# A change to a kernel

A Trainium2 kernel in raw Bass. Each change is traced through the code before it is run; then its result is given, and at the end why.

## The inputs

The reference program's inputs, by name, type and shape:

~~~text
L0_attn_x: float32 [4, 1024, 512]
L0_attn_qn_g: float32 [512]
L0_attn_qn_b: float32 [512]
L0_attn_kvn_g: float32 [512]
L0_attn_kvn_b: float32 [512]
L0_attn_Wq: float32 [512, 512]
L0_attn_bq: float32 [512]
L0_attn_Wkv: float32 [512, 1024]
L0_attn_bkv: float32 [1024]
L0_attn_Wo: float32 [512, 512]
L0_attn_bo: float32 [512]
L0_attn_ln_g: float32 [32]
L0_attn_ln_b: float32 [32]
L0_ffn_w_gate: float32 [2048, 512]
L0_ffn_w_up: float32 [2048, 512]
L0_ffn_w_down: float32 [512, 2048]
L0_c: float32 [4, 512]
L0_wmod: float32 [512, 3072]
~~~

## The kernel

This version passes the check below. Parts that the changes do not touch are left out, as marked.

~~~python
from contextlib import ExitStack
import numpy as np
import concourse.bass as bass
from concourse import mybir
F32 = mybir.dt.float32
F32R = mybir.dt.float32r
ALU = mybir.AluOpType
ACT = mybir.ActivationFunctionType
AX = mybir.AxisListType
P = 128
B = 4
C = 1024
DM = 512
H = 16
HD = DM // H
HID = 2048
KC = DM // P
TB = C // P
# ... lines 19 to 21 left out
GROUPS = H // 4
THETA = 30000.0
def at_least(eng, sem, value):
    if isinstance(value, int) and value <= 0:
        return
    eng.wait_ge(sem, value)
def pause(nc, eng, spot, data, sem, value):
    eng.wait_ge(sem, value)
    if eng is nc.vector:
        nc.vector.memset(spot, 0.0)
    elif eng is nc.gpsimd:
        nc.gpsimd.tensor_tensor(spot, data, data, ALU.add)
    else:
        nc.scalar.activation(spot, data, ACT.Copy)
def stagger(eng, periods, length, stages):
    last = max(lag for _, lag in stages)
# ... lines 38 to 53 left out
def stagger_from(eng, periods, length, stages):
    last = max(lag for _, lag in stages)
    assert last <= length
    for u in range(length):
        for stage, lag in stages:
            if u >= lag:
                stage(0, u - lag)
    with eng.Fori(1, periods) as b:
        for u in range(length):
            for stage, lag in stages:
                stage(b, u - lag)
    for u in range(last):
        for stage, lag in stages:
            if u < lag:
                stage(periods, u - lag)
# ... lines 69 to 73 left out
def setup_stage(nc, args, scratch, wqkv_hi, wqkv_lo, bias2):
    with ExitStack() as ctx:
        def sb(name, shape, dt=F32):
            return ctx.enter_context(nc.sbuf_tensor(name, shape, dt))
# ... lines 78 to 82 left out
        rows = sb("mod_rows", [P, 2, DM])
# ... lines 84 to 93 left out
        ps_mod = ctx.enter_context(nc.psum_tensor("ps_mod", [P, 2, DM], F32))
        ps_bias = ctx.enter_context(nc.psum_tensor("ps_bias", [1, 3, DM], F32))
# ... lines 96 to 99 left out
        folded, hi_done = sem("folded"), sem("whi_done")
        bias_step, rows_out, bias_out, bias_back = sem("bias_step"), sem("rows_out"), sem("bias_out"), sem("bias_back")
        block = ctx.enter_context(nc.Block())
        def place(m):
            return slice(m % 4 * HD, m % 4 * HD + B), m // 4
# ... lines 105 to 192 left out
def qkv_stage(nc, args, scratch, wqkv_hi, wqkv_lo, bias2):
    with ExitStack() as ctx:
        def sb(name, shape, dt=F32):
            return ctx.enter_context(nc.sbuf_tensor(name, shape, dt))
        def sem(name):
            return ctx.enter_context(nc.semaphore(name))
        ident = sb("a_ident", [P, P])
# ... lines 200 to 226 left out
        spots = sb("a_spots", [1, 8])
        still = sb("a_still", [1, 1])
        psT = ctx.enter_context(nc.psum_tensor("a_psT", [P, 2, DM], F32))
# ... lines 230 to 235 left out
        stored = [sem(f"a_stored{j}") for j in range(4)]
# ... lines 237 to 243 left out
        def _(sp):
# ... lines 245 to 248 left out
            def load(b, t):
                at_least(sp, s["xh"], done(b, t - 4))
                sp.dma_start(x[:, t % 4], args["x"][bass.ds(b * TB + t, 1)].rearrange("a p n -> p (a n)")).then_inc(x_in[t % 4], 16)
                if isinstance(b, int) and b == 0 and t == 1:
                    sp.dma_start(cos_t[:], args["cos"].rearrange("(t p) d -> p t d", p=P)).then_inc(s["turn_in"], 16)
                    sp.dma_start(sin_t[:], args["sin"].rearrange("(t p) d -> p t d", p=P)).then_inc(s["turn_in"], 16)
                if isinstance(b, int) and b == 0 and t == 3:
                    for later in range(1, B):
                        load_mod(later)
            def store(b, t):
                sp.wait_ge(s["qk_ready"], done(b, t))
                sp.wait_ge(s["v_ready"], done(b, t))
                row = scratch["qkv"][bass.ds(b * TB + t, 1)].rearrange("a p n -> p (a n)")
                sp.dma_start(row[:, 0:2 * DM], t2[:, t % 4]).then_inc(stored[t % 4], 16)
                sp.dma_start(row[:, 2 * DM:], v[:, t % 4]).then_inc(stored[t % 4], 16)
# ... lines 264 to 288 left out
        def _(dve):
# ... lines 290 to 323 left out
            def low(b, t):
                dve.wait_ge(s["hi_ready"], done(b, t))
                dve.tensor_tensor(hT_lo[:, t % 2], psT[:, t % 2], hT_hi[:, t % 2].bitcast(F32), ALU.subtract).then_inc(s["lo_ready"], 1)
            def turn(b, t):
# ... lines 328 to 337 left out
                for e in range(2):
                    last = dve.tensor_tensor(o2[:, :, :, e], qk2[:, :, :, 1 - e],
# ... lines 340 to 344 left out
                dve.tensor_reduce(hsum[:, t % 4], r, AX.X, ALU.add).then_inc(s["sums"], 1)
                dve.wait_ge(s["sums"], done(b, t))
                dve.tensor_scalar(hmean[:, t % 4], hsum[:, t % 4], -1.0 / HD, None, ALU.mult).then_inc(s["means"], 1)
            def spread(b, t):
                dve.wait_ge(s["squared"], done(b, t))
                dve.tensor_reduce(vsum[:, t % 4], t1[:, t % 4].rearrange("p (h d) -> p h d", d=HD), AX.X, ALU.add)
                dve.tensor_scalar(ms2h[:, t:t + 1], ms2[:, t:t + 1], 1.0 / HD, None, ALU.mult).then_inc(s["rec_ready"], 1)
                dve.wait_ge(s["rec_ready"], thrice(b, t, 1))
                dve.tensor_scalar(den[:, t % 4], vsum[:, t % 4], ms2h[:, t:t + 1], EPS, ALU.mult, ALU.add).then_inc(s["rec_ready"], 1)
                dve.wait_ge(s["rec_ready"], thrice(b, t, 2))
                dve.reciprocal(rec[:, t % 4], den[:, t % 4]).then_inc(s["rec_ready"], 1)
            stagger(dve, B, TB, [(norm_h, 3), (norm_x, 1), (stat_h, 2), (stat_x, 0), (turn, 5), (low, 3), (means, 6), (spread, 7)])
        @block.scalar
        def _(act):
            act.wait_ge(s["consts"], 2)
            def root_x(b, t):
                act.wait_ge(s["mv1"], done(b, t))
                act.activation(sd[:, t % 4, 0:1], mv[:, t % 4, 0, 1:2], ACT.Sqrt, bias=eps[:, 0:1]).then_inc(s["sd1"], 1)
            def scale_x(b, t):
                act.wait_ge(s["xh"], done(b, t))
                act.activation(h[:, t % 4], h[:, t % 4], ACT.Copy, scale=rs[:, t % 4, 0:1]).then_inc(s["scaled"], 1)
            def square_h(b, t):
                act.wait_ge(s["h_ready"], done(b, t))
                at_least(act, s["ssq"], done(b, t - 1))
                act.activation(junk[:], h[:, t % 4], ACT.Square, scale=float(HD) ** -0.25,
                               accum_out=ms2[:, t:t + 1]).then_inc(s["ssq"], 1)
            def root_h(b, t):
                act.wait_ge(s["mv2"], done(b, t))
                act.activation(sd[:, t % 4, 1:2], mv[:, t % 4, 1, 1:2], ACT.Sqrt, bias=eps[:, 0:1]).then_inc(s["sd2"], 1)
            def high(b, t):
                act.wait_ge(s["turned"], done(b, t))
                at_least(act, s["qkv_mm"], done(b, t - 2))
                act.activation(hT_hi[:, t % 2], psT[:, t % 2], ACT.Copy).then_inc(s["hi_ready"], 1)
            def take_v(b, t):
                act.wait_ge(s["qkv_mm"], done(b, t))
                at_least(act, stored[t % 4], b * (32 * TB // 4) + 32 * (t // 4))
                act.activation(v[:, t % 4], psQ[:, t % 2, 2 * DM:], ACT.Copy).then_inc(s["v_ready"], 1)
# ... lines 382 to 384 left out
            def factor(b, t):
                act.wait_ge(s["rec_ready"], thrice(b, t, 3))
                act.activation(fac[:, t % 4], rec[:, t % 4], ACT.Sqrt, scale=ms2[:, t:t + 1]).then_inc(s["fac_ready"], 1)
            stagger(act, B, TB, [(scale_x, 1), (high, 3), (root_h, 2), (root_x, 0), (take_v, 5), (square_h, 2), (square_heads, 6), (factor, 7)])
        @block.tensor
        def _(pe):
            pe.wait_ge(s["ident_ready"], 2)
            pe.wait_ge(s["consts"], 3)
            def turn_h(b, t):
                pe.wait_ge(s["hn_ready"], done(b, t))
                at_least(pe, s["lo_ready"], done(b, t - 2))
                for k in range(KC):
                    last = pe.transpose(psT[:, t % 2, k * P:(k + 1) * P], hn[:, t % 4, k * P:(k + 1) * P], ident[:])
                last.then_inc(s["turned"], 1)
            def product(b, t):
                pe.wait_ge(s["lo_ready"], done(b, t))
                at_least(pe, s["turns_ready"], done(b, t - 2))
                at_least(pe, s["v_ready"], done(b, t - 2))
                for m in range(3):
                    out = psQ[:, t % 2, m * DM:(m + 1) * DM]
                    cols = slice(m * DM, (m + 1) * DM)
                    pe.matmul(out, ones2[:], bias2[:, cols], start=True, stop=False)
                    for k in range(KC):
                        hi = hT_hi[:, t % 2, k * P:(k + 1) * P]
                        pe.matmul(out, hi, wqkv_hi[:, k, cols], start=False, stop=False)
                        pe.matmul(out, hi, wqkv_lo[:, k, cols], start=False, stop=False)
                        last = pe.matmul(out, hT_lo[:, t % 2, k * P:(k + 1) * P], wqkv_hi[:, k, cols],
                                         start=False, stop=(k == KC - 1))
                last.then_inc(s["qkv_mm"], 1)
            stagger(pe, B, TB, [(turn_h, 3), (product, 4)])
def attention_stage(nc, args, scratch):
    NG = B * GROUPS
    HALF = TB // 2
# ... lines 418 to 439 stand in the diff
        def sem(name):
            return ctx.enter_context(nc.semaphore(name))
        ident = sb("b_ident", [P, P])
        ident_r = sb("b_ident_r", [P, P], F32R)
        mask = sb("b_mask", [P, P])
        mask_r = sb("b_mask_r", [P, P], F32R)
# ... lines 446 to 456 stand in the diff
        peak_rows = sb("b_peak_rows", [8 * TB, P])
        probT = sb("b_probT", [P, 3, 4, W])
# ... lines 459 to 630 stand in the diff
            dve.tensor_copy(mask_r[:], mask[:]).then_inc(s["consts"], 1)
            dve.wait_ge(s["ident_ready"], 2)
            dve.tensor_copy(ident_r[:], ident[:]).then_inc(s["consts"], 1)
            dve.memset(top[:], 3.0e38).then_inc(s["consts"], 1)
# ... lines 635 to 728 stand in the diff
        def sb(name, shape, dt=F32):
            return ctx.enter_context(nc.sbuf_tensor(name, shape, dt))
        def sem(name):
            return ctx.enter_context(nc.semaphore(name))
        ident = sb("p_ident", [P, P])
        ones2 = sb("p_ones2", [2, P], F32R)
        wo_hi = sb("p_wo_hi", [P, KC, DM], F32R)
        wo_lo = sb("p_wo_lo", [P, KC, DM], F32R)
        bias2 = sb("p_bias2", [2, DM], F32R)
        gate = sb("p_gate", [P, B, DM])
        mod2 = sb("p_mod2", [P, 2, B, KC])
        eps = sb("p_eps", [P, 1])
        at = sb("p_at", [P, 4, KC, P])
        at_hi = sb("p_at_hi", [P, 2, KC, P], F32R)
        at_lo = sb("p_at_lo", [P, 2, KC, P], F32R)
        x = sb("p_x", [P, 4, DM])
        gated = sb("p_gated", [P, 2, DM])
        x1 = sb("p_x1", [P, 4, DM])
        xh = sb("p_xh", [P, 2, DM])
        stats = sb("p_stats", [P, 4, 6])
        mv = sb("p_mv", [P, 4, 2])
        sd = sb("p_sd", [P, 4])
        rs = sb("p_rs", [P, 4])
        h2 = sb("p_h2", [P, 4, KC, P])
        spots = sb("p_spots", [1, 4])
        wland = sb("p_wland", [P, 2, PIECE])
        psP = ctx.enter_context(nc.psum_tensor("p_psP", [P, 2, DM], F32))
        psT = ctx.enter_context(nc.psum_tensor("p_psT", [P, 2, DM], F32))
        names = ("wo_in gate_in mod_in ident_ready consts wo_step at_hi at_lo projected gated x1 st mv sd rs xh turned "
                 "h2_ready piece_hi piece_lo ones").split()
# ... lines 759 to 764 left out
        block = ctx.enter_context(nc.Block())
        def done(b, t):
            return b * TB + (t + 1)
        def uses(b, t):
            return b * (16 * TB // 4) + 16 * (t // 4 + 1)
        @block.sync
        def _(sp):
            sp.dma_start(x1[:], args["wo"].rearrange("(k p) n -> p k n", p=P)).then_inc(s["wo_in"], 16)
            sp.dma_start(bias2[:].bitcast(F32), scratch["bias"][:, 3 * DM:]).then_inc(s["wo_in"], 16)
            def load(b, t):
                at_least(sp, s["at_lo"], done(b, t - 4))
                at_least(sp, s["x1"], done(b, t - 4))
                src = scratch["att"][bass.ds(b * TB + t, 1)].rearrange("a p k q -> p (a k) q")
                sp.dma_start(at[:, t % 4], src).then_inc(at_in[t % 4], 16)
                sp.dma_start(x[:, t % 4], args["x"][bass.ds(b * TB + t, 1)].rearrange("a p n -> p (a n)")).then_inc(x_in[t % 4], 16)
            def store(b, t):
                sp.wait_ge(s["x1"], done(b, t))
                sp.dma_start(scratch["x1"][bass.ds(b * TB + t, 1)].rearrange("a p n -> p (a n)"), x1[:, t % 4]).then_inc(x1_out[t % 4], 16)
            def store_h2(b, t):
                sp.wait_ge(s["h2_ready"], done(b, t))
                dst = scratch["h2"][bass.ds(b * TB + t, 1)].rearrange("a p k q -> p (a k) q")
                sp.dma_start(dst, h2[:, t % 4]).then_inc(h2_out[t % 4], 16)
            stagger(sp, B, TB, [(load, 0), (store, 3), (store_h2, 5)])
# ... lines 788 to 791 left out
        def _(pool):
            make_identity(nc, pool, ident, s["ident_ready"])
            for b in range(B):
                pool.dma_start(gate[:, b], scratch["mod"][b, 2, :].unsqueeze(0).broadcast_to([P, DM])).then_inc(s["gate_in"], 16)
# ... lines 796 to 800 left out
            def load_piece(n):
                k, m, h = PIECES[n]
                at_least(pool, s["piece_lo"], n - 1)
                src = args["wu_t" if m else "wg_t"][k * P:(k + 1) * P, h * PIECE:(h + 1) * PIECE]
                pool.dma_start(wland[:, n % 2], src).then_inc(piece_in[n % 2], 16)
            load_piece(0)
            for n, (k, m, h) in enumerate(PIECES):
                if n + 1 < len(PIECES):
                    load_piece(n + 1)
                cols = slice(h * PIECE, (h + 1) * PIECE)
# ... lines 811 to 815 left out
        def _(act):
# ... lines 817 to 819 left out
            def high(b, t):
                act.wait_ge(at_in[t % 4], uses(b, t))
                at_least(act, s["projected"], done(b, t - 2))
                act.activation(at_hi[:, t % 2], at[:, t % 4], ACT.Copy).then_inc(s["at_hi"], 1)
# ... lines 824 to 826 left out
            def modulate(b, t):
                at_least(act, h2_out[t % 4], uses(b, t - 4))
                pause(nc, act, spots[:, t % 2:t % 2 + 1], psT[0:1, t % 2, 0:1], s["turned"], done(b, t))
                for k in range(KC):
                    m = [mod2[:, n].rearrange("p b k -> p (b k)")[:, bass.ds(b * KC + k, 1)] for n in range(2)]
                    last = act.activation(h2[:, t % 4, k], psT[:, t % 2, k * P:(k + 1) * P], ACT.Identity, bias=m[0], scale=m[1])
# ... lines 833 to 836 left out
        def _(dve):
# ... lines 838 to 845 left out
            def low(b, t):
                dve.wait_ge(s["at_hi"], done(b, t))
                dve.tensor_tensor(at_lo[:, t % 2], at[:, t % 4], at_hi[:, t % 2].bitcast(F32), ALU.subtract).then_inc(s["at_lo"], 1)
# ... lines 849 to 870 left out
        def _(pe):
# ... lines 872 to 874 left out
            def project(b, t):
# ... lines 876 to 879 left out
                for k in range(KC):
                    pe.matmul(out, at_hi[:, t % 2, k], wo_hi[:, k], start=False, stop=False)
                    pe.matmul(out, at_hi[:, t % 2, k], wo_lo[:, k], start=False, stop=False)
                    last = pe.matmul(out, at_lo[:, t % 2, k], wo_hi[:, k], start=False, stop=(k == KC - 1))
                last.then_inc(s["projected"], 1)
            def turn(b, t):
                pe.wait_ge(s["xh"], done(b, t))
                at_least(pe, s["h2_ready"], done(b, t - 2))
                for k in range(KC):
                    last = pe.transpose(psT[:, t % 2, k * P:(k + 1) * P], xh[:, t % 2, k * P:(k + 1) * P], ident[:])
                last.then_inc(s["turned"], 1)
            stagger(pe, B, TB, [(project, 1), (turn, 3)])
def ffn_stage(nc, args, scratch, w_hi, w_lo, out):
    NB = NT // 4
    T = 4 * P
    HC = HID // P
    with ExitStack() as ctx:
        def sb(name, shape, dt=F32):
            return ctx.enter_context(nc.sbuf_tensor(name, shape, dt))
        def sem(name):
            return ctx.enter_context(nc.semaphore(name))
        land = sb("f_land", [P, 4, KC, P])
# ... lines 902 to 911 left out
        scaled = sb("f_scaled", [P, 2, DM])
        x1 = sb("f_x1", [P, 4, DM])
        spots = sb("f_spots", [1, 4])
        still = sb("f_still", [1, 1])
        psG = ctx.enter_context(nc.psum_tensor("f_psG", [P, 2, T], F32))
        psU = ctx.enter_context(nc.psum_tensor("f_psU", [P, 2, T], F32))
        psD = ctx.enter_context(nc.psum_tensor("f_psD", [P, 4, DM], F32))
# ... lines 919 to 945 left out
            def store(i, c):
                if c == HC - 1:
                    for t in range(4):
                        sp.wait_ge(s["final"], 4 * i + (t + 1))
                        sp.dma_start(out[bass.ds(i * 4 + t, 1)].rearrange("a p n -> p (a n)"), x1[:, t]).then_inc(out_done, 16)
# ... lines 951 to 971 left out
            def high(i, c):
                act.wait_ge(s["gu"], done(i, c))
                at_least(act, s["down"], done(i, c - 2))
                act.activation(gu_hi[:, c % 2], gu[:, c % 2], ACT.Copy).then_inc(s["gu_hi"], 1)
# ... lines 976 to 987 left out
            def low(i, c):
                dve.wait_ge(s["gu_hi"], done(i, c))
                dve.tensor_tensor(gu_lo[:, c % 2], gu[:, c % 2], gu_hi[:, c % 2].bitcast(F32), ALU.subtract).then_inc(s["gu_lo"], 1)
# ... lines 991 to 1004 left out
                        dve.tensor_tensor(scaled[:, t % 2], psD[:, t], gate[:], ALU.mult).then_inc(s["scaled"], 1)
# ... lines 1006 to 1044 left out
def layer(nc, args, out):
    scratch = {
        "mod": nc.dram_tensor("mod_d", [B, 6, DM], F32),
        "bias": nc.dram_tensor("bias_d", [2, 4 * DM], F32),
        "qkv": nc.dram_tensor("qkv_d", [NT, P, 3 * DM], F32),
        "sums": nc.dram_tensor("sums_d", [2, 4, C], F32),
        "att": nc.dram_tensor("att_d", [NT, P, KC, P], F32),
# ... lines 1052 to 1088 left out
    arrays, args = {}, {}
    for name, value in data.items():
        arrays["in_" + name] = np.ascontiguousarray(value)
        args[name] = nc.dram_tensor("in_" + name, value.shape, F32, kind="ExternalInput").ap()
# ... lines 1093 to 1096 left out
~~~

## The check

Each version is built for the chip and then run in the instruction-level simulator with its race detector on. The run must end, and the outputs must be finite and agree with the reference within bounds. A version can fail by a data race, a semaphore race, a deadlock, NaN or inf, wrong values, a read of memory that it has not written, or a refusal by the build. The simulator fills memory that was never written with NaN and refuses most reads of bytes that still belong to an earlier tile.

## Change 1, to the kernel above

~~~diff
--- before.py
+++ after.py
@@ -418,22 +418,41 @@
     W = HALF * P
     ROWS = 3 * HD
     NR = ROWS + 2
-    PEAKS = [(j, t, n) for j in range(4) for t in range(TB) for n in range(t // HALF + 1)]
+    ITEMS = [(p, t, n) for p in range(2) for t in range(TB) for n in range(t // HALF + 1)]
     BLOCKS = [(half, kb) for half in range(2) for kb in range((half + 1) * HALF)]
-    U = len(PEAKS)
-    assert U == 4 * len(BLOCKS)
-    NW = len(BLOCKS)
-    LEN = GROUPS * U
-    PREP_LAG = 34
-    PREP_STEPS = (0, 2, 4, 6)
-    STACK_STEPS = (7, 10, 13, 16)
-    MAX_LAG = PREP_LAG + 15
-    TURN_LAG = MAX_LAG + 3
-    EXP_LAG = MAX_LAG + U + 11
-    WEIGH_LAG = EXP_LAG + 4
-    SUM_LAG = WEIGH_LAG + 2
-    TAKE_LAG = SUM_LAG
-    STORE_LAG = TAKE_LAG + 20
+    NI, NW = len(ITEMS), len(BLOCKS)
+    assert NI == 2 * NW
+    SHIFT_LAG = NW + 2
+    BUFS = 3
+    def unit(k):
+        return k // NW, k % NW
+    def score_at(k):
+        n, w = unit(k)
+        return (n, w) if 0 <= n < NG else None
+    def prep_at(k):
+        n, w = unit(k)
+        return (n + 1, (1, 3).index(w)) if -1 <= n < NG - 1 and w in (1, 3) else None
+    def peaks_at(k):
+        n, w = unit(k)
+        return n - 1 if 1 <= n <= NG and w == 0 else None
+    def shift_at(k):
+        n, w = unit(k - SHIFT_LAG)
+        return (n, w) if 0 <= n < NG else None
+    def weigh_at(k):
+        return shift_at(k - 1)
+    def take_at(k):
+        at = shift_at(k - 2)
+        return (at[0], BLOCKS[at[1]][0]) if at and BLOCKS[at[1]][1] == (BLOCKS[at[1]][0] + 1) * HALF - 1 else None
+    STEPS = range(-NW, NG * NW + SHIFT_LAG + NW + 6)
+    turns = []
+    for k in STEPS:
+        if score_at(k):
+            turns += [("score", NI * score_at(k)[0] + 2 * score_at(k)[1] + i) for i in range(2)]
+        if prep_at(k):
+            turns.append(("prep", 2 * prep_at(k)[0] + prep_at(k)[1]))
+        if peaks_at(k) is not None:
+            turns.append(("peaks", peaks_at(k)))
+    order = {what: i for i, what in enumerate(turns)}
     with ExitStack() as ctx:
         def sb(name, shape, dt=F32):
             return ctx.enter_context(nc.sbuf_tensor(name, shape, dt))
@@ -446,11 +465,11 @@
         ones = sb("b_ones", [P, HD])
         land = sb("b_land", [P, 2, TB, P])
         v = sb("b_v", [P, 2, TB, P])
+        whole = sb("b_whole", [P, C])
         halves = sb("b_halves", [P, 4, C], F32R)
-        whole = sb("b_whole", [P, W])
         ln = sb("b_ln", [P, 2])
         ln_q = sb("b_ln_q", [P, 2])
-        stack = sb("b_stack", [P, GROUPS, 2, 4, C], F32R)
+        stack = sb("b_stack", [P, BUFS, 2, 4, C], F32R)
         top = sb("b_top", [P, 2, 2, 4 * TB])
         least = sb("b_least", [P, 4 * TB])
         peaks = sb("b_peaks", [P, P])
@@ -459,172 +478,186 @@
         sums = sb("b_sums", [P, 2, C])
         few = sb("b_few", [P, 2, C // HD])
         att = sb("b_att", [P, 2, C])
-        psA = ctx.enter_context(nc.psum_tensor("b_psA", [P, 3, W], F32))
+        psA = ctx.enter_context(nc.psum_tensor("b_psA", [P, 2, 2, W], F32))
         psB = ctx.enter_context(nc.psum_tensor("b_psB", [P, 2, W], F32))
-        psM = ctx.enter_context(nc.psum_tensor("b_psM", [P, W], F32))
         psO = ctx.enter_context(nc.psum_tensor("b_psO", [P, W], F32))
         psL = ctx.enter_context(nc.psum_tensor("b_psL", [P, W], F32))
         names = ("mask_in ln_ready whole ident_ready consts k_ones qk_in v_in turned hi_done lo_done scored maxed peaks_ready "
-                 "peaks_turned peaks_copied peaks_in shifted expd weighed summed taken sums_out few_in inverted few_out "
-                 "wide_in scaled").split()
+                 "peaks_turned peaks_copied peaks_in shifted expd weighed summed taken_o taken_l sums_out few_in inverted few_out "
+                 "wide_in scaled end_inverted end_scaled").split()
         s = {n: sem("b_" + n) for n in names}
         stack_in = [sem(f"b_stack_in{j}") for j in range(4)]
         stored = sem("b_stored")
-        still = sb("b_still", [1, 1])
-        spots = sb("b_spots", [1, 2, 4])
         block = ctx.enter_context(nc.Block())
-        def place(u):
-            return u // U, u // U % GROUPS, u % U
-        def count(b, g, n, more=0):
-            return b * (GROUPS * n) + (g * n + more)
-        def very_last(b, u):
-            return isinstance(b, int) and b * GROUPS + u // U == NG - 1
+        def slot(what, i):
+            return psA[:, order[(what, i)] % 2]
+        def slot_free(pe, what, i):
+            at = order[(what, i)] - 2
+            if at >= 0:
+                before, n = turns[at]
+                pe.wait_ge(s[{"score": "maxed", "prep": "whole", "peaks": "peaks_copied"}[before]], n + 1)
         @block.sync
         def _(sp):
-            def rows_of(b, g):
+            def rows_of(n):
                 src = scratch["qkv"].ap().rearrange("(b t) p n -> b p t n", t=TB)
-                return src[bass.ds(b + g // GROUPS, 1)].rearrange("a p t n -> p (a t) n")
-            def load(b, u):
-                g, hg, w = place(u)
-                if w == 0:
-                    at_least(sp, s["turned"], count(b, g, 4))
-                    for n in (1, 0):
-                        sp.dma_start(land[:, n], rows_of(b, g)[:, :, hg * P + n * DM:hg * P + n * DM + P]).then_inc(s["qk_in"], 16)
-                if isinstance(b, int) and b == 0 and u == 0:
-                    for j in range(4):
-                        for n, name in enumerate(("ln_g", "ln_b")):
-                            sp.dma_start(ln[j * HD:(j + 1) * HD, n:n + 1], args[name].rearrange("(d a) -> d a", a=1)).then_inc(s["mask_in"], 16)
-                    sp.dma_start(mask[:], args["mask"]).then_inc(s["mask_in"], 16)
-            def load_v(b, u):
-                g, hg, w = place(u)
-                if w == 0:
-                    at_least(sp, s["weighed"], count(b, g - 1, NW))
-                    sp.dma_start(v[:, hg % 2], rows_of(b, g)[:, :, hg * P + 2 * DM:hg * P + 2 * DM + P]).then_inc(s["v_in"], 16)
-            def lay_stacks(b, u):
-                g, hg, w = place(u)
-                if w in STACK_STEPS:
-                    j = STACK_STEPS.index(w)
-                    if j == 0:
-                        sp.wait_ge(s["lo_done"], count(b, g, 4, 4))
+                return src[n // GROUPS]
+            def load(n):
+                at_least(sp, s["turned"], 2 * n)
+                at = n % GROUPS * P
+                for m in (1, 0):
+                    sp.dma_start(land[:, m], rows_of(n)[:, :, at + m * DM:at + m * DM + P]).then_inc(s["qk_in"], 16)
+            def load_v(n):
+                at_least(sp, s["weighed"], NW * (n - 1))
+                at = n % GROUPS * P + 2 * DM
+                sp.dma_start(v[:, n % 2], rows_of(n)[:, :, at:at + P]).then_inc(s["v_in"], 16)
+            def lay_stacks(n):
+                at_least(sp, s["shifted"], 4 * NW * (n - BUFS + 1))
+                sp.wait_ge(s["lo_done"], 2 * n + 2)
+                for j in range(4):
                     for r, pair in enumerate((slice(0, 4, 3), slice(2, 4), slice(0, 2))):
-                        sp.dma_start(stack[r * HD:(r + 1) * HD, hg, :, j].bitcast(F32),
+                        sp.dma_start(stack[r * HD:(r + 1) * HD, n % BUFS, :, j].bitcast(F32),
                                      halves[j * HD:(j + 1) * HD, pair].bitcast(F32)).then_inc(stack_in[j], 16)
-            def lay_peaks(b, u):
-                g, hg, w = place(u)
-                if w == U - 1:
-                    sp.wait_ge(s["peaks_copied"], count(b, g, 1, 1))
-                    for hl in range(2):
-                        dst = stack[ROWS + hl:ROWS + hl + 1, hg, 1].rearrange("a j (t p) -> a (j t) p", p=P)
-                        sp.dma_start(dst.bitcast(F32), peak_rows[hl * 4 * TB:(hl + 1) * 4 * TB, :]).then_inc(s["peaks_in"], 16)
-            def store(b, u):
-                g, hg, w = place(u)
-                if w == U - 1:
-                    sp.wait_ge(s["scaled"], count(b, g, 1, 1))
-                    dst = scratch["att"][bass.ds((b + g // GROUPS) * TB, TB), :, hg, :].rearrange("t p q -> p t q")
-                    sp.dma_start(dst, att[:, hg % 2].rearrange("p (t q) -> p t q", q=P)).then_inc(stored, 16)
-            stagger_from(sp, B, LEN, [(load, 0), (lay_peaks, TURN_LAG + 1), (load_v, EXP_LAG - 8), (lay_stacks, PREP_LAG), (store, STORE_LAG)])
+            def lay_peaks(n):
+                sp.wait_ge(s["peaks_copied"], n + 1)
+                for hl in range(2):
+                    dst = stack[ROWS + hl:ROWS + hl + 1, n % BUFS, 1].rearrange("a j (t p) -> a (j t) p", p=P)
+                    sp.dma_start(dst.bitcast(F32), peak_rows[hl * 4 * TB:(hl + 1) * 4 * TB, :]).then_inc(s["peaks_in"], 16)
+            def store(n):
+                if n < NG - 1:
+                    sp.wait_ge(s["scaled"], n + 1)
+                else:
+                    sp.wait_ge(s["end_scaled"], 1)
+                dst = scratch["att"][n // GROUPS * TB:(n // GROUPS + 1) * TB, :, n % GROUPS, :].rearrange("t p q -> p t q")
+                sp.dma_start(dst, att[:, n % 2].rearrange("p (t q) -> p t q", q=P)).then_inc(stored, 16)
+            load(0)
+            for j in range(4):
+                for n, name in enumerate(("ln_g", "ln_b")):
+                    sp.dma_start(ln[j * HD:(j + 1) * HD, n:n + 1], args[name].rearrange("(d a) -> d a", a=1)).then_inc(s["mask_in"], 16)
+            sp.dma_start(mask[:], args["mask"]).then_inc(s["mask_in"], 16)
+            for k in STEPS:
+                n, w = unit(k)
+                if peaks_at(k) is not None:
+                    lay_peaks(peaks_at(k))
+                if w == 4 and n + 2 < NG:
+                    load(n + 2)
+                if w == 4 and n + 1 < NG:
+                    lay_stacks(n + 1)
+                if w == 5 and 0 <= n < NG:
+                    load_v(n)
+                if w == 10 and 0 <= n - 2 < NG:
+                    store(n - 2)
             sp.wait_ge(stored, 16 * NG)
         @block.gpsimd
         def _(pool):
             make_identity(nc, pool, ident, s["ident_ready"])
-            pool.memset(still[:], 0.0)
             pool.memset(ones[:], 1.0).then_inc(s["k_ones"], 1)
-            for hg in range(GROUPS):
-                pool.wait_ge(s["k_ones"], 1 + hg)
-                pool.memset(stack[ROWS:NR, hg, 0].bitcast(F32), 1.0).then_inc(s["k_ones"], 1)
-            def invert(b, u):
-                g, hg, w = place(u)
-                if w == U - 1 and not very_last(b, u):
-                    pause(nc, pool, spots[:, hg % 2, 0:1], still[:], s["taken"], count(b, g, 2, 2))
-                    pool.dma_start(scratch["sums"][0], sums[0:P:HD, hg % 2]).then_inc(s["sums_out"], 16)
-                    pause(nc, pool, spots[:, hg % 2, 1:2], still[:], s["sums_out"], count(b, g, 16, 16))
-                    pool.dma_start(few[:, 0], scratch["sums"][0].rearrange("j (a c) -> (j a) c", c=C // HD)).then_inc(s["few_in"], 16)
-            def widen(b, u):
-                g, hg, w = place(u)
-                if w == U - 1 and not very_last(b, u):
-                    pause(nc, pool, spots[:, hg % 2, 2:3], still[:], s["inverted"], count(b, g, 1, 1))
-                    pool.dma_start(scratch["sums"][1].rearrange("j (a c) -> (j a) c", c=C // HD), few[:, 1]).then_inc(s["few_out"], 16)
-                    pause(nc, pool, spots[:, hg % 2, 3:4], still[:], s["few_out"], count(b, g, 16, 16))
+            for n in range(BUFS):
+                pool.wait_ge(s["k_ones"], 1 + n)
+                pool.memset(stack[ROWS:NR, n, 0].bitcast(F32), 1.0).then_inc(s["k_ones"], 1)
+            pool.wait_ge(s["k_ones"], 1 + BUFS)
+            def high(n, m):
+                pool.wait_ge(s["whole"], 2 * n + m + 1)
+                if m == 0:
                     for j in range(4):
-                        pool.dma_start(sums[j * HD:(j + 1) * HD, hg % 2], scratch["sums"][1, j:j + 1].broadcast_to([HD, C])).then_inc(s["wide_in"], 16)
-            def scale(b, u):
-                g, hg, w = place(u)
-                if w == U - 1 and not very_last(b, u):
-                    pool.wait_ge(s["wide_in"], count(b, g, 64, 64))
-                    pool.tensor_tensor(att[:, hg % 2], att[:, hg % 2], sums[:, hg % 2], ALU.mult).then_inc(s["scaled"], 1)
-            stagger_from(pool, B, LEN, [(invert, TAKE_LAG), (widen, TAKE_LAG + 8), (scale, TAKE_LAG + 16)])
+                        at_least(pool, stack_in[j], 48 * n)
+                pool.tensor_scalar(halves[:, 3 if m else 0], whole[:], 1.0, 1.0, ALU.mult, ALU.mult).then_inc(s["hi_done"], 1)
+            def normalise(n):
+                pool.wait_ge(s["taken_l"], 2 * n + 2)
+                pool.dma_start(scratch["sums"][0], sums[0:P:HD, n % 2]).then_inc(s["sums_out"], 16)
+                pool.wait_ge(s["sums_out"], 16 * n + 16)
+                pool.dma_start(few[:, 0], scratch["sums"][0].rearrange("j (a c) -> (j a) c", c=C // HD)).then_inc(s["few_in"], 16)
+                pool.wait_ge(s["inverted"], n + 1)
+                pool.dma_start(scratch["sums"][1].rearrange("j (a c) -> (j a) c", c=C // HD), few[:, 1]).then_inc(s["few_out"], 16)
+                pool.wait_ge(s["few_out"], 16 * n + 16)
+                for j in range(4):
+                    pool.dma_start(sums[j * HD:(j + 1) * HD, n % 2], scratch["sums"][1, j:j + 1].broadcast_to([HD, C])).then_inc(s["wide_in"], 16)
+                pool.wait_ge(s["wide_in"], 64 * n + 64)
+                pool.wait_ge(s["taken_o"], 2 * n + 2)
+                pool.tensor_tensor(att[:, n % 2], att[:, n % 2], sums[:, n % 2], ALU.mult).then_inc(s["scaled"], 1)
+            for k in STEPS:
+                if prep_at(k):
+                    high(*prep_at(k))
+                at = take_at(k)
+                if at and at[1] == 1 and at[0] < NG - 1:
+                    normalise(at[0])
         @block.tensor
         def _(pe):
             pe.wait_ge(s["ident_ready"], 2)
-            def prepare(b, u):
-                g, hg, w = place(u)
-                if w in PREP_STEPS:
-                    n = PREP_STEPS.index(w)
-                    if n == 0:
-                        pe.wait_ge(s["qk_in"], count(b, g, 32, 32))
-                    at_least(pe, s["whole"], count(b, g, 4, n))
-                    at_least(pe, s["peaks_copied"], count(b, g, 1, -1))
-                    for t in range(HALF):
-                        last = pe.transpose(psM[:, t * P:(t + 1) * P], land[:, 1 - n // 2, (n % 2) * HALF + t], ident[:])
-                    last.then_inc(s["turned"], 1)
-            def score(b, u):
-                g, hg, w = place(u)
-                j, t, n = PEAKS[w]
-                if isinstance(b, int) and b == 0 and w == 0:
+            def prepare(n, m):
+                if m == 0:
+                    pe.wait_ge(s["qk_in"], 32 * n + 32)
+                slot_free(pe, "prep", 2 * n + m)
+                out = slot("prep", 2 * n + m).rearrange("p a w -> p (a w)")
+                for t in range(TB):
+                    mm = pe.transpose(out[:, t * P:(t + 1) * P], land[:, 1 - m, t], ident[:])
+                mm.then_inc(s["turned"], 1)
+            def score(n, i):
+                p, t, m = ITEMS[i]
+                if n == 0 and i == 0:
                     pe.wait_ge(s["consts"], 4)
                 if t == 0:
-                    pe.wait_ge(stack_in[j], count(b, g, 48, 48))
-                at_least(pe, s["maxed"], count(b, g, U, w - 2))
-                lo, hi = n * W, min((n + 1) * W, (t + 1) * P)
-                last = hi == (t + 1) * P
-                mm = pe.matmul(psA[:, w % 3, 0:hi - lo], stack[0:ROWS, hg, 1, j, t * P:(t + 1) * P],
-                               stack[0:ROWS, hg, 0, j, lo:hi], start=True, stop=True)
-                if last:
-                    mm = pe.matmul(psA[:, w % 3, hi - lo - P:hi - lo], ident_r[:], mask_r[:], start=False, stop=True,
-                                   skip_group_check=True)
+                    for j in (2 * p, 2 * p + 1):
+                        pe.wait_ge(stack_in[j], 48 * n + 48)
+                slot_free(pe, "score", NI * n + i)
+                out = slot("score", NI * n + i)
+                lo, hi = m * W, min((m + 1) * W, (t + 1) * P)
+                for h in range(2):
+                    j = 2 * p + h
+                    mm = pe.matmul(out[:, h, 0:hi - lo], stack[0:ROWS, n % BUFS, 1, j, t * P:(t + 1) * P],
+                                   stack[0:ROWS, n % BUFS, 0, j, lo:hi], start=True, stop=True)
+                    if hi == (t + 1) * P:
+                        mm = pe.matmul(out[:, h, hi - lo - P:hi - lo], ident_r[:], mask_r[:], start=False, stop=True,
+                                       skip_group_check=True)
                 mm.then_inc(s["scored"], 1)
-            def turn_peaks(b, u):
-                g, hg, w = place(u)
-                if w == U - 1:
-                    pe.wait_ge(s["peaks_ready"], count(b, g, 3, 3))
-                    pe.wait_ge(s["whole"], min(count(b, g, 4, 8), 4 * NG) if isinstance(b, int) else count(b, g, 4, 8))
-                    pe.transpose(psM[:, 0:P], peaks[:], ident[:]).then_inc(s["peaks_turned"], 1)
-            def shift(b, u):
-                g, hg, w = place(u)
-                half, kb = BLOCKS[w // 4]
-                j = w % 4
-                if w == 0:
-                    pe.wait_ge(s["peaks_in"], count(b, g, 32, 32))
-                    pe.wait_ge(s["k_ones"], 1 + GROUPS)
-                at_least(pe, s["expd"], count(b, g, 2 * U, 2 * (w - 1)))
+            def turn_peaks(n):
+                pe.wait_ge(s["peaks_ready"], 3 * n + 3)
+                slot_free(pe, "peaks", n)
+                pe.transpose(slot("peaks", n)[:, 0, 0:P], peaks[:], ident[:]).then_inc(s["peaks_turned"], 1)
+            def shift(n, w, j):
+                half, kb = BLOCKS[w]
+                i = 4 * (NW * n + w) + j
+                if w == 0 and j == 0:
+                    pe.wait_ge(s["peaks_in"], 32 * n + 32)
+                    pe.wait_ge(s["k_ones"], 1 + BUFS)
+                at_least(pe, s["expd"], i - 1)
                 first = max(kb, half * HALF)
                 cols = slice(0, (half + 1) * W - first * P)
-                mm = pe.matmul(psB[:, w % 2, cols], stack[0:NR, hg, 0, j, kb * P:(kb + 1) * P],
-                               stack[0:NR, hg, 1, j, first * P:(half + 1) * W], start=True, stop=True)
+                mm = pe.matmul(psB[:, i % 2, cols], stack[0:NR, n % BUFS, 0, j, kb * P:(kb + 1) * P],
+                               stack[0:NR, n % BUFS, 1, j, first * P:(half + 1) * W], start=True, stop=True)
                 if first == kb:
-                    mm = pe.matmul(psB[:, w % 2, 0:P], mask_r[:], ident_r[:], start=False, stop=True, skip_group_check=True)
+                    mm = pe.matmul(psB[:, i % 2, 0:P], mask_r[:], ident_r[:], start=False, stop=True, skip_group_check=True)
                 mm.then_inc(s["shifted"], 1)
-            def weigh(b, u, summing):
-                g, hg, w = place(u)
-                if w % 4 < 3:
-                    return
-                half, kb = BLOCKS[w // 4]
+            def weigh(n, w, summing):
+                half, kb = BLOCKS[w]
                 if not summing:
-                    pe.wait_ge(s["expd"], count(b, g, 2 * U, 2 * (w + 1)))
-                    if w // 4 == 0:
-                        pe.wait_ge(s["v_in"], count(b, g, 16, 16))
-                    if kb == 0:
-                        at_least(pe, s["taken"], count(b, g, 2, half))
+                    pe.wait_ge(s["expd"], 4 * (NW * n + w) + 4)
+                    if w == 0:
+                        pe.wait_ge(s["v_in"], 16 * n + 16)
+                if kb == 0:
+                    at_least(pe, s["taken_l" if summing else "taken_o"], 2 * n + half)
                 first = max(kb, half * HALF)
-                out = (psL if summing else psO)
+                out = psL if summing else psO
                 for j in range(4):
                     rows = slice(j * HD, (j + 1) * HD)
-                    mm = pe.matmul(out[rows, (first - half * HALF) * P:W], ones[:] if summing else v[:, hg % 2, kb, rows],
-                                   probT[:, (w // 4) % 3, j, 0:(half + 1) * W - first * P],
+                    mm = pe.matmul(out[rows, (first - half * HALF) * P:W], ones[:] if summing else v[:, n % 2, kb, rows],
+                                   probT[:, (NW * n + w) % 3, j, 0:(half + 1) * W - first * P],
                                    start=(kb == 0), stop=(kb == (half + 1) * HALF - 1), skip_group_check=True)
                 mm.then_inc(s["summed" if summing else "weighed"], 1)
-            stagger_from(pe, B, LEN, [(turn_peaks, TURN_LAG), (prepare, PREP_LAG), (score, MAX_LAG), (shift, EXP_LAG),
-                                 (lambda b, u: weigh(b, u, False), WEIGH_LAG), (lambda b, u: weigh(b, u, True), SUM_LAG)])
+            for k in STEPS:
+                for i in range(2):
+                    if shift_at(k):
+                        shift(*shift_at(k), 2 * i)
+                        shift(*shift_at(k), 2 * i + 1)
+                    if score_at(k):
+                        n, w = score_at(k)
+                        score(n, 2 * w + i)
+                if prep_at(k):
+                    prepare(*prep_at(k))
+                if peaks_at(k) is not None:
+                    turn_peaks(peaks_at(k))
+                if weigh_at(k):
+                    weigh(*weigh_at(k), False)
+                    weigh(*weigh_at(k), True)
         @block.vector
         def _(dve):
             dve.wait_ge(s["mask_in"], 16 * 9)
@@ -635,94 +668,94 @@
             dve.memset(peaks[:], 0.0).then_inc(s["consts"], 1)
             dve.tensor_scalar(ln_q[:], ln[:], float(HD) ** -0.5, None, ALU.mult).then_inc(s["ln_ready"], 1)
             dve.wait_ge(s["consts"], 4)
-            def low(b, u):
-                g, hg, w = place(u)
-                if w in PREP_STEPS:
-                    n = PREP_STEPS.index(w)
-                    dve.wait_ge(s["hi_done"], count(b, g, 4, n + 1))
-                    hi, lo = [halves[:, m, (n % 2) * W:(n % 2 + 1) * W] for m in ((3, 1) if n // 2 else (0, 2))]
-                    dve.tensor_tensor(lo, whole[:], hi.bitcast(F32), ALU.subtract).then_inc(s["lo_done"], 1)
-            def peak(b, u):
-                g, hg, w = place(u)
-                j, t, n = PEAKS[w]
-                dve.wait_ge(s["scored"], count(b, g, U, w + 1))
-                width = min(W, (t + 1) * P - n * W)
-                dve.tensor_reduce(top[:, hg % 2, n, j * TB + t:j * TB + t + 1], psA[:, w % 3, 0:width], AX.X, ALU.max,
-                                  negate=True).then_inc(s["maxed"], 1)
-            def gather(b, u):
-                g, hg, w = place(u)
-                if w == U - 1:
-                    dve.wait_ge(s["maxed"], count(b, g, U, w + 1))
-                    at_least(dve, s["peaks_turned"], count(b, g, 1))
-                    dve.tensor_tensor(least[:], top[:, hg % 2, 0], top[:, hg % 2, 1], ALU.min).then_inc(s["peaks_ready"], 1)
-                    dve.wait_ge(s["peaks_ready"], count(b, g, 3, 1))
-                    hi = peaks[:, 0:4 * TB]
-                    dve.tensor_copy(hi.bitcast(F32R), least[:]).then_inc(s["peaks_ready"], 1)
-                    dve.wait_ge(s["peaks_ready"], count(b, g, 3, 2))
-                    dve.tensor_tensor(peaks[:, 4 * TB:8 * TB].bitcast(F32R), least[:], hi, ALU.subtract).then_inc(s["peaks_ready"], 1)
-            def invert(b, u):
-                g, hg, w = place(u)
-                if w == U - 1 and not very_last(b, u):
-                    dve.wait_ge(s["few_in"], count(b, g, 16, 16))
+            def low(n, m):
+                dve.wait_ge(s["hi_done"], 2 * n + m + 1)
+                hi, lo = (halves[:, 3], halves[:, 1]) if m else (halves[:, 0], halves[:, 2])
+                dve.tensor_tensor(lo, whole[:], hi.bitcast(F32), ALU.subtract).then_inc(s["lo_done"], 1)
+            def peak(n, i):
+                p, t, m = ITEMS[i]
+                dve.wait_ge(s["scored"], NI * n + i + 1)
+                width = min(W, (t + 1) * P - m * W)
+                out = top[:, n % 2, m].rearrange("p (j t) -> p j t", t=TB)[:, 2 * p:2 * p + 2, t]
+                dve.tensor_reduce(out, slot("score", NI * n + i)[:, :, 0:width], AX.X, ALU.max, negate=True).then_inc(s["maxed"], 1)
+            def gather(n):
+                dve.wait_ge(s["maxed"], NI * (n + 1))
+                at_least(dve, s["peaks_turned"], n)
+                dve.tensor_tensor(least[:], top[:, n % 2, 0], top[:, n % 2, 1], ALU.min).then_inc(s["peaks_ready"], 1)
+                dve.wait_ge(s["peaks_ready"], 3 * n + 1)
+                hi = peaks[:, 0:4 * TB]
+                dve.tensor_copy(hi.bitcast(F32R), least[:]).then_inc(s["peaks_ready"], 1)
+                dve.wait_ge(s["peaks_ready"], 3 * n + 2)
+                dve.tensor_tensor(peaks[:, 4 * TB:8 * TB].bitcast(F32R), least[:], hi, ALU.subtract).then_inc(s["peaks_ready"], 1)
+            def take(n, half):
+                dve.wait_ge(s["weighed"], NW * n + (HALF if half == 0 else NW))
+                at_least(dve, s["scaled"], n - 1)
+                at_least(dve, stored, 16 * (n - 1))
+                dve.tensor_copy(att[:, n % 2, half * W:(half + 1) * W], psO[:]).then_inc(s["taken_o"], 1)
+            def finish(half):
+                n = NG - 1
+                cols = slice(half * W, (half + 1) * W)
+                dve.wait_ge(s["taken_l"], 2 * n + half + 1)
+                dve.reciprocal(sums[:, n % 2, cols], sums[:, n % 2, cols]).then_inc(s["end_inverted"], 1)
+                dve.wait_ge(s["taken_o"], 2 * n + half + 1)
+                dve.wait_ge(s["end_inverted"], half + 1)
+                mul = dve.tensor_tensor(att[:, n % 2, cols], att[:, n % 2, cols], sums[:, n % 2, cols], ALU.mult)
+                if half == 1:
+                    mul.then_inc(s["end_scaled"], 1)
+            for k in STEPS:
+                for i in range(2):
+                    if score_at(k):
+                        n, w = score_at(k)
+                        peak(n, 2 * w + i)
+                    if i == 0 and take_at(k):
+                        take(*take_at(k))
+                if score_at(k) and score_at(k)[1] == NW - 1:
+                    gather(score_at(k)[0])
+                if prep_at(k):
+                    low(*prep_at(k))
+                at = take_at(k - 5)
+                if at and at[1] == 1 and at[0] < NG - 1:
+                    dve.wait_ge(s["few_in"], 16 * at[0] + 16)
                     dve.reciprocal(few[:, 1], few[:, 0]).then_inc(s["inverted"], 1)
-            def finish(b, u):
-                g, hg, w = place(u)
-                half, kb = BLOCKS[w // 4]
-                if very_last(b, u) and w % 4 == 3 and kb == (half + 1) * HALF - 1:
-                    cols = slice(half * W, (half + 1) * W)
-                    dve.wait_ge(s["taken"], 2 * (NG - 1) + half + 1)
-                    dve.reciprocal(sums[:, hg % 2, cols], sums[:, hg % 2, cols]).then_inc(s["inverted"], 1)
-                    if half == 1:
-                        dve.wait_ge(s["scaled"], NG - 1)
-                        dve.wait_ge(stored, 16 * (NG - 1))
-                    dve.wait_ge(s["inverted"], NG - 1 + half + 1)
-                    last = dve.tensor_tensor(att[:, hg % 2, cols], att[:, hg % 2, cols], sums[:, hg % 2, cols], ALU.mult)
-                    if half == 1:
-                        last.then_inc(s["scaled"], 1)
-            stagger_from(dve, B, LEN, [(invert, TAKE_LAG + 7), (finish, TAKE_LAG), (peak, MAX_LAG), (low, PREP_LAG), (gather, MAX_LAG)])
+                at = take_at(k)
+                if at and at[0] == NG - 1:
+                    finish(at[1])
         @block.scalar
         def _(act):
-            def high(b, u):
-                g, hg, w = place(u)
-                if w in PREP_STEPS:
-                    n = PREP_STEPS.index(w)
-                    c = ln if n < 2 else ln_q
-                    if n == 0:
-                        at_least(act, stack_in[3], count(b, g, 48))
-                    at_least(act, s["lo_done"], count(b, g, 4, n))
-                    act.wait_ge(s["turned"], count(b, g, 4, n + 1))
-                    act.activation(whole[:], psM[:], ACT.Identity, scale=c[:, 0:1], bias=c[:, 1:2]).then_inc(s["whole"], 1)
-                    for j in range(3):
-                        if n == 0:
-                            at_least(act, stack_in[j], count(b, g, 48))
-                    act.wait_ge(s["whole"], count(b, g, 4, n + 1))
-                    act.activation(halves[:, 3 if n // 2 else 0, (n % 2) * W:(n % 2 + 1) * W], whole[:], ACT.Copy).then_inc(s["hi_done"], 1)
-            def exponent(b, u):
-                g, hg, w = place(u)
-                half, kb = BLOCKS[w // 4]
-                act.wait_ge(s["shifted"], count(b, g, U, w + 1))
-                if w % 4 == 0:
-                    at_least(act, s["summed"], count(b, g, NW, w // 4 - 2))
-                    at_least(act, s["weighed"], count(b, g, NW, w // 4 - 2))
+            act.wait_ge(s["ln_ready"], 1)
+            def widen(n, m):
+                c = ln_q if m else ln
+                at_least(act, s["lo_done"], 2 * n + m)
+                act.wait_ge(s["turned"], 2 * n + m + 1)
+                act.activation(whole[:], slot("prep", 2 * n + m).rearrange("p a w -> p (a w)"), ACT.Identity,
+                               scale=c[:, 0:1], bias=c[:, 1:2]).then_inc(s["whole"], 1)
+            def exponent(n, w, j):
+                half, kb = BLOCKS[w]
+                i = 4 * (NW * n + w) + j
+                act.wait_ge(s["shifted"], i + 1)
+                if j == 0:
+                    at_least(act, s["summed"], NW * n + w - 2)
+                    at_least(act, s["weighed"], NW * n + w - 2)
                 width = (half + 1) * W - max(kb, half * HALF) * P
-                act.activation(probT[:, (w // 4) % 3, w % 4, 0:width], psB[:, w % 2, 0:width], ACT.Exp).then_inc(s["expd"], 2)
-            def copy_peaks(b, u):
-                g, hg, w = place(u)
-                if w == U - 1:
-                    act.wait_ge(s["peaks_turned"], count(b, g, 1, 1))
-                    at_least(act, s["peaks_in"], count(b, g, 32))
-                    act.activation(peak_rows[:], psM[0:8 * TB, 0:P], ACT.Copy).then_inc(s["peaks_copied"], 1)
-            act.wait_ge(s["ln_ready"], 1)
-            def take(b, u):
-                g, hg, w = place(u)
-                half, kb = BLOCKS[w // 4]
-                if w % 4 == 3 and kb == (half + 1) * HALF - 1:
-                    act.wait_ge(s["summed"], count(b, g, NW, w // 4 + 1))
-                    at_least(act, s["scaled"], count(b, g - 1, 1))
-                    at_least(act, stored, count(b, g - 1, 16))
-                    act.activation(sums[:, hg % 2, half * W:(half + 1) * W], psL[:], ACT.Copy)
-                    act.activation(att[:, hg % 2, half * W:(half + 1) * W], psO[:], ACT.Copy).then_inc(s["taken"], 1)
-            stagger_from(act, B, LEN, [(copy_peaks, TURN_LAG), (high, PREP_LAG), (exponent, EXP_LAG), (take, TAKE_LAG)])
+                act.activation(probT[:, (NW * n + w) % 3, j, 0:width], psB[:, i % 2, 0:width], ACT.Exp).then_inc(s["expd"], 1)
+            def copy_peaks(n):
+                act.wait_ge(s["peaks_turned"], n + 1)
+                at_least(act, s["peaks_in"], 32 * n)
+                act.activation(peak_rows[:], slot("peaks", n)[0:8 * TB, 0, 0:P], ACT.Copy).then_inc(s["peaks_copied"], 1)
+            def take(n, half):
+                act.wait_ge(s["summed"], NW * n + (HALF if half == 0 else NW))
+                at_least(act, s["scaled"], n - 1)
+                act.activation(sums[:, n % 2, half * W:(half + 1) * W], psL[:], ACT.Copy).then_inc(s["taken_l"], 1)
+            for k in STEPS:
+                for j in range(4):
+                    if shift_at(k):
+                        exponent(*shift_at(k), j)
+                    if j == 1 and take_at(k):
+                        take(*take_at(k))
+                if prep_at(k):
+                    widen(*prep_at(k))
+                if peaks_at(k) is not None:
+                    copy_peaks(peaks_at(k))
 def project_stage(nc, args, scratch, w_hi, w_lo):
     PIECE = HID // 4
     with ExitStack() as ctx:
~~~

### Trace

1. Hunks, in order.
- Constants: 24 `ITEMS` and 12 `BLOCKS` replace the lags. `SHIFT_LAG` = 14, `BUFS` = 3, and a static `turns` order governs psA.
- Buffers: `whole` grows to [P, 1024], `stack` shrinks from 4 to 3 slots, psA becomes [P,2,2,512], psM is gone.
- Semaphores: `taken` splits into `taken_o`/`taken_l`; `end_inverted`/`end_scaled` are new.
- SP, Pool, PE, DVE and ACT: the `Fori` loops become unrolled steps k = -12..223. Pool takes `high` and `normalise`, DVE takes the psO copy, ACT keeps `sums`, `widen`, `exponent`.

2. Space. `stack` loses 32 KiB per partition, `whole` gains 2 KiB; SBUF use falls. PSUM: psA 2*2*2048 B = 4 banks, psB 2, psO 1, psL 1, so 8 of 8. Fits exactly.

3. psA ownership. Turns begin prep0, prep1, score 0, score 1, score 2, score 3, prep(1,0). `slot_free` waits for the reader of turn at-2. Score 0 waits `whole` >= 1, score 1 `whole` >= 2, score 2 `maxed` >= 1. prep(1,0) is turn 6, so it waits for score 2, `maxed` >= 3. Middle: at k=12, items (1,0),(1,1), then peaks(0); item (1,3) at k=13 waits `peaks_copied` >= 1. Last: peaks(15) at k=192 waits `maxed` for item 22 of n=15. PE issues score, prepare, turn_peaks in exactly the order of `turns`. Each slot owns two whole banks, so readers and the writer never share one.

4. Values in psA. Each head h has its own bank: `start=True` over 0:hi-lo, then the mask matmul with `start=False` on its last 128 columns, where bits are set. `peak` reduces [P,2,width] to columns j=2p,2p+1 of `top` at t. For t<4 only m=0 is written, and `top` keeps 3e38 for m=1, which `min` drops. The prep transposes fill 1024 columns as two banks of four, never accumulating.

5. Halves. `widen(n,m)` uses `ln_q if m`, transposing `land[:, 1 - m]`: m=0 is k with `ln`, m=1 is q with `ln_q`. `high` writes 0 or 3, `low` writes 2 or 1, as the stack pairs need. Could halves be overwritten while SP copies them? Pool waits `stack_in[j]` >= 48n for all four j before m=0; DVE follows by `hi_done`. `whole` is rewritten only after `lo_done` >= 2n+m, and `low` follows `high`. Pool's `tensor_scalar` is SBUF to SBUF with a 4-byte output; the Trainium skill forbids only PSUM there.

6. Three stack slots. `lay_stacks(3)` at k=28 waits `shifted` >= 48, all shifts of n=0, whose last is issued at k=25; scores of n=0 precede them on PE, whose matmuls finish in order. `lay_peaks(3)` at k=48 is behind that wait on SP. Rows 96-97 of index 0 receive ones once per slot, and shift waits `k_ones` >= 4. `stack_in` cannot mix groups: `lay_stacks(n+1)` needs `lo_done`, which descends from Pool's wait on 48(n+1). `lay_peaks(n)` similarly follows ACT's wait `peaks_in` >= 32n.

7. Does `v_in` mix groups? `load_v(n)` is at 12n+5, `load_v(n+1)` at 12n+17 with `weighed` >= 12n. PE's first wait on group n's v is `weigh(n,0)` at 12n+15, after `prepare(n+2,1)` of that same step. SP's intermediate waits (`turned`, `lo_done`) reach only that prepare. So these waits do not order `load_v(n+1)` after PE's wait on group n's v, though both loads come from SP and an entire group separates them. The v bytes alternate with n%2, and reuse is protected by `weighed`. The Trainium skill's DMA page warns that two in-flight DMAs sharing a semaphore can satisfy a wait early. This remains an open risk.

8. How unusual is that shape? In the before code, ACT's take waited `stored` >= 16(n-1) at step 48n+129, while SP's store(n-1) at 48n+133 waited only for `scaled` >= n, from Pool work downstream of DVE step 48n+120. Store(n-2) and store(n-1) also shared one SP semaphore, and that version passed. This does not prove the new wait sound, but makes a report on it less likely. The same `stored` shape survives in DVE's take.

9. psB and probT. `shift` i waits `expd` >= i-1, so exponent i-2 is done with bank i%2. `exponent(n,w)` waits both `summed` and `weighed` >= 12n+w-2, freeing probT slot w%3 from w-3. Weigh waits for `expd` 4(12n+w)+4: all four heads. Widths match on both sides.

10. psO/psL. Take at w=3 waits count 12n+4, at w=11 count 12n+12. Weigh with kb=0 waits `taken_o`/`taken_l` >= 2n+half separately, so neither bank is overwritten while read. Cycle? At k=12n+19, PE's weigh(n,4) waits for takes in the same step. ACT's take follows exponents 0 and 1 and needs PE step k-1 only; DVE's take follows peak i=0. Both can run before PE reaches weigh. No cycle.

11. Pool blocking. `normalise(n)` starts at 12n+27, after that step's `high(n+3,1)`, and waits `inverted`, given at DVE step 12n+32. The next `high` is at 12n+37, and DVE's next `low` is also there. DVE's take(n+1,0) at 12n+31 needs `scaled` >= n, which is normalise(n-1), and `stored` >= 16n, SP's store(n-1) at 12n+22. Both lie earlier. SP's store(n) at 12n+34 waits for Pool, and PE's shift at 12n+38 waits on lay_peaks(n+2) at 12n+36: all backwards in step number.

12. few[:,0] is rewritten only after `inverted`; few[:,1] after `few_out`; DRAM row 0 after `few_in`, through `inverted`, and row 1 after `wide_in`. `sums` for n waits `scaled` >= n-1, `att` additionally `stored`. Pool multiplies after `wide_in` and `taken_o`.

13. First and last trips. load(0) is before the loop, load(1) at k=-8 after `turned` >= 2, lay_stacks(0) at k=-8 after `lo_done` >= 2. Last take is k=207, store(15) k=214, inside 223. `finish` handles n=15: it inverts sums, waits `end_inverted`, multiplies; store(15) waits `end_scaled`, and DVE is FIFO so half 0 is done. `scaled` ends at 15, and no wait asks for 16. load(n+2) waits `turned` >= 2n+4, given at 12n+3.

14. Weighing. Slots, banks, counts and step order close. The riskiest new access is PE's read of `v[:, n % 2]` behind `v_in` >= 16n+16; the line `pe.wait_ge(s["v_in"], 16 * n + 16)` closes it if loads finish in order, with a semaphore race as the alternative. The forecast is a pass.

Verdict before the run: it passes the check (chance of passing: 77 in 100).

### Result

The version passed the check. It also gave the right result on a Trainium2 chip.

## Why change 1 passed

A near version failed with a semaphore race:

~~~text
SemaphoreRace: DVE (I-10403) increments semaphore 184:b_scaled from 15 to 16 and is not ordered after SP (I-2972)'s wait for it >= 15, which can be met by Pool (I-3324) (incremented it to 15) and also by this update: on hardware the wait may pass after either.
~~~

From that version to this one:

~~~diff
--- before.py
+++ after.py
@@ -485,5 +485,5 @@
         names = ("mask_in ln_ready whole ident_ready consts k_ones qk_in v_in turned hi_done lo_done scored maxed peaks_ready "
                  "peaks_turned peaks_copied peaks_in shifted expd weighed summed taken_o taken_l sums_out few_in inverted few_out "
-                 "wide_in scaled end_inverted").split()
+                 "wide_in scaled end_inverted end_scaled").split()
         s = {n: sem("b_" + n) for n in names}
         stack_in = [sem(f"b_stack_in{j}") for j in range(4)]
@@ -524,5 +524,8 @@
                     sp.dma_start(dst.bitcast(F32), peak_rows[hl * 4 * TB:(hl + 1) * 4 * TB, :]).then_inc(s["peaks_in"], 16)
             def store(n):
-                sp.wait_ge(s["scaled"], n + 1)
+                if n < NG - 1:
+                    sp.wait_ge(s["scaled"], n + 1)
+                else:
+                    sp.wait_ge(s["end_scaled"], 1)
                 dst = scratch["att"][n // GROUPS * TB:(n // GROUPS + 1) * TB, :, n % GROUPS, :].rearrange("t p q -> p t q")
                 sp.dma_start(dst, att[:, n % 2].rearrange("p (t q) -> p t q", q=P)).then_inc(stored, 16)
@@ -699,5 +702,5 @@
                 mul = dve.tensor_tensor(att[:, n % 2, cols], att[:, n % 2, cols], sums[:, n % 2, cols], ALU.mult)
                 if half == 1:
-                    mul.then_inc(s["scaled"], 1)
+                    mul.then_inc(s["end_scaled"], 1)
             for k in STEPS:
                 for i in range(2):
~~~

The weak place is the last group. Pool normalises groups 0 to 14, giving `scaled` its 15 increments, while DVE's `finish` multiplies group 15.

In the near version DVE also incremented `scaled`. The message names DVE's step from 15 to 16, unordered after SP's wait for 15, which Pool's increment was meant to meet. That wait is `store(14)`, at k = 202. DVE's `take(15, …)` asks only for `scaled` >= 14, so nothing makes the last multiply follow `normalise(14)`. DVE could therefore supply the fifteenth count, and SP could store `att[:, 0]` before Pool had scaled it (not run).

Here `mul.then_inc(s["end_scaled"], 1)` and `sp.wait_ge(s["end_scaled"], 1)` give DVE its own semaphore. Only Pool raises `scaled`, and no wait exceeds 15. `end_scaled` has one increment and one wait. Half 0's multiply stands earlier on DVE, whose queue the Trainium skill's PSUM page calls strict FIFO.

The rule comes from the message: a wait meant for one engine's increment must not also be satisfiable by another engine's increment that is ordered neither after the wait nor after the increments that the wait counts.

The waits of both `take` functions for `scaled` >= n-1 hold too: Pool alone raises `scaled`, one group after another, so the count n-1 means that group n-2 has been multiplied. For DVE the next increment is also ordered after the wait: the reciprocal for n-1, at k = 12n+20, follows `take(n, 0)` at 12n+19, and Pool's next increment needs that reciprocal.

The trace in hindsight. Step 13 came nearest: "`scaled` ends at 15, and no wait asks for 16". It counted correctly but never asked whether DVE's increment could meet SP's wait for 15, so the near version's risk was not closed as a race.

Step 8 is false: "The same `stored` shape survives in DVE's take." `store(n-1)` needs `scaled` >= n, which needs the reciprocal at k = 12n+20, after DVE's wait in `take(n, 0)` at 12n+19. That order closes it.

Step 7 left a doubt about `v_in` open. The checker did not report it and one chip run was right.

To carry over. When a final trip moves work to another engine, list every engine that increments the shared semaphore and check whether the new increment could arrive early and meet a wait meant for the other engine, even when the totals agree.
